# A change to a kernel

A Trainium2 kernel in raw Bass. Each change is traced through the code before it is run; then its result is given, and at the end why.

## The inputs

The reference program's inputs, by name, type and shape:

~~~text
L0_attn_a_hidden_states: float32 [4, 512, 128]
L0_attn_a_Wq: float32 [128, 128]
L0_attn_a_Wk: float32 [128, 128]
L0_attn_a_Wv: float32 [128, 128]
L0_attn_a_Wo: float32 [128, 128]
L0_attn_a_norm_w: float32 [16]
L0_attn_b_W_Q: float32 [128, 128]
L0_attn_b_W_K: float32 [128, 128]
L0_attn_b_W_V: float32 [128, 128]
L0_ffn_Wqkv: float32 [6, 128, 3072]
L0_ffn_q_scale: float32 [6, 64]
L0_ffn_k_scale: float32 [6, 64]
L0_ffn_Wo: float32 [6, 1024, 128]
L0_ffn_ln_g: float32 [6, 128]
L0_ffn_ln_b: float32 [6, 128]
L0_ffn_W1: float32 [6, 128, 682]
L0_ffn_b1: float32 [6, 682]
L0_ffn_W2: float32 [6, 341, 128]
L0_ffn_b2: float32 [6, 128]
~~~

## The kernel

This version passes the check below. Parts that the changes do not touch are left out, as marked.

~~~python
LOG = {}
import numpy as np
def build_hybrid(nc, x_in, tabs, wa, wb, wf, out):
    import math
    from contextlib import ExitStack
    import concourse.bass as bass
    from concourse import mybir
    F32, BF16 = mybir.dt.float32, mybir.dt.bfloat16
    ALU, ACT, AX = mybir.AluOpType, mybir.ActivationFunctionType, mybir.AxisListType
    C = 128
    B, N = 4, 512
    TOK = B * N
    DEPTH, HEADS, DH, WIN = 6, 16, 64, 32
    HQ = 4
    QUADS = HEADS // HQ
    TILES = N // 128
    FF = 341
    FFC = [128, 128, FF - 256]
    EPS = 1e-5
    AH, AD = 8, 16
    LN2 = math.log(2.0)
    ctx = ExitStack()
    with ctx:
        def sb(name, shape, dt=F32, scope=ctx):
            return scope.enter_context(nc.sbuf_tensor(name, shape, dt))
        def sem(name, scope=ctx):
            return scope.enter_context(nc.semaphore(name))
        class Signal:
            def __init__(self, name, per=1, count=1, ahead=0):
                self.sem, self.per, self.count, self.ahead = sem(name), per, count, ahead
        class Steps:
            def __init__(self, eng, step, used=((1, 0),)):
                self.eng, self.step = eng, step
                self.known = {} if isinstance(step, int) else {(m, c): eng.snap(step * m + c) for m, c in used}
            def count(self, sig, at=0):
                key = (sig.count * sig.per, (at + 1 + sig.ahead - sig.count) * sig.per)
                if isinstance(self.step, int):
                    assert self.step * key[0] + key[1] > 0
                    return self.step * key[0] + key[1]
                if key not in self.known:
                    LOG.setdefault(str(self.eng.engine), set()).add(key)
                    self.known[key] = self.eng.snap(self.step * key[0] + key[1])
                return self.known[key]
        ps = ctx.enter_context(nc.psum_tensor("ps", [128, 8, 512], F32))
        xT = sb("xT", [C, TOK])
        zT = sb("zT", [C, TOK])
# ... lines 47 to 50 left out
        def stage_a():
            scope = ExitStack()
            with scope:
                def t(name, shape):
                    return sb("a_" + name, shape, scope=scope)
# ... lines 56 to 62 left out
                S = {n: Signal("a_" + n) for n in (
# ... lines 64 to 69 left out
                def _(sp):
                    parts = [(xT[:, :], x_in), (mean_w[:, :], tabs["mean_w"]), (ident[:, :], tabs["ident"]),
                             (wq[:, :], wa["wq"]), (wk[:, :], wa["wk"]), (wv[:, :], wa["wv"]), (wo[:, :], wa["wo"]),
                             (headmask[:, :], tabs["headmask"]), (blockmask[:, :], tabs["blockmask"]),
                             (causal[:, :], tabs["causal"]), (nw[:, :], wa["nw"])]
                    sp.sem_inc(S["z"].sem, 1)
                    for dst, src in parts:
                        sp.dma_start(dst, src).then_inc(loaded, 16)
                    n_loaded[0] += 16 * len(parts)
                @block.tensor
                def _(pe):
                    pe.wait_ge(loaded, 16 * 11)
                    with pe.Fori(0, B) as b:
                        with pe.Fori(0, TILES) as i:
# ... lines 84 to 88 left out
                            nc.tensor.matmul(ps[:, 1, 0:128], mean_w[:, :], sq[:, :], start=True, stop=True).then_inc(S["var"].sem, 1)
                            pe.wait_ge(S["xn"].sem, now.count(S["xn"]))
                            nc.tensor.matmul(ps[:, 2, 0:128], wq[:, :], xn[:, :], start=True, stop=True)
                            nc.tensor.matmul(ps[:, 2, 128:256], wk[:, :], xn[:, :], start=True, stop=True)
                            nc.tensor.matmul(ps[:, 2, 256:384], xn[:, :], wv[:, :], start=True, stop=True)
                            nc.tensor.matmul(ps[:, 2, 384:512], xn[:, :], wk[:, :], start=True, stop=True).then_inc(S["prj"].sem, 1)
                            pe.wait_ge(S["prj_sb"].sem, now.count(S["prj_sb"]))
                            pe.wait_ge(S["kz"].sem, now.count(S["kz"]))
# ... lines 97 to 113 left out
                            pe.wait_ge(S["x"].sem, now.count(S["x"]))
                            nc.tensor.matmul(ps[:, 0, 0:128], mean_w[:, :], xT[:, cols], start=True, stop=True).then_inc(S["mean2"].sem, 1)
                            pe.wait_ge(S["sq2"].sem, now.count(S["sq2"]))
                            nc.tensor.matmul(ps[:, 1, 0:128], mean_w[:, :], sq[:, :], start=True, stop=True).then_inc(S["var2"].sem, 1)
                @block.scalar
                def _(act):
                    act.preload_act_table_set("natural_log_exp_and_others")
                    with act.Fori(0, B * TILES) as n:
# ... lines 122 to 124 left out
                        act.wait_ge(S["var"].sem, now.count(S["var"]))
                        nc.scalar.activation(rstd[:, :], ps[:, 1, 0:128], ACT.Ln, bias=EPS).then_inc(S["lnv"].sem, 1)
                        act.wait_ge(S["lnv"].sem, now.count(S["lnv"]))
                        nc.scalar.activation(rstd[:, :], rstd[:, :], ACT.Exp, scale=-0.5).then_inc(S["rstd"].sem, 1)
                        act.wait_ge(S["prj"].sem, now.count(S["prj"]))
                        nc.scalar.activation(prj[:, :], ps[:, 2, :], ACT.Copy).then_inc(S["prj_sb"].sem, 1)
# ... lines 131 to 142 left out
                        act.wait_ge(S["var2"].sem, now.count(S["var2"]))
                        nc.scalar.activation(rstd[:, :], ps[:, 1, 0:128], ACT.Ln, bias=EPS).then_inc(S["lnv2"].sem, 1)
                        act.wait_ge(S["lnv2"].sem, now.count(S["lnv2"]))
                        nc.scalar.activation(rstd[:, :], rstd[:, :], ACT.Exp, scale=-0.5).then_inc(S["rstd2"].sem, 1)
                @block.vector
                def _(dve):
                    dve.wait_ge(loaded, 16 * 11)
                    reset = sem("a_reset", scope)
                    with dve.Fori(0, B) as b:
# ... lines 152 to 154 left out
                        with dve.Fori(0, TILES) as i:
# ... lines 156 to 160 left out
                            dve.wait_ge(S["mean"].sem, now.count(S["mean"]))
                            nc.vector.tensor_tensor(xc[:, :], xT[:, cols], ps[:, 0, 0:128], ALU.subtract).then_inc(S["xc"].sem, 1)
                            dve.wait_ge(S["rstd"].sem, now.count(S["rstd"]))
                            nc.vector.tensor_tensor(xn[:, :], xc[:, :], rstd[:, :], ALU.mult).then_inc(S["xn"].sem, 1)
                            dve.wait_ge(S["prj_sb"].sem, now.count(S["prj_sb"]))
                            nc.vector.tensor_tensor_scan(zc[:, :], prj[:, 128:256], prj[:, 128:256], carry[:, :], ALU.add, ALU.bypass).then_inc(S["zc"].sem, 1)
                            nc.vector.tensor_tensor(kz[:, :, :], prj[:, 128:256].unsqueeze(1).broadcast_to([C, AH, 128]),
                                                    headmask[:, :].unsqueeze(2).broadcast_to([C, AH, 128]), ALU.mult).then_inc(S["kz"].sem, 1)
                            dve.wait_ge(S["zc"].sem, now.count(S["zc"]))
                            nc.vector.tensor_copy(carry[:, :], zc[:, 127:128]).then_inc(S["carry"].sem, 1)
                            nc.vector.tensor_tensor(qz[:, :], prj[:, 0:128], zc[:, :], ALU.mult).then_inc(S["qz"].sem, 1)
                            dve.wait_ge(S["s"].sem, now.count(S["s"]))
                            nc.vector.tensor_tensor(st[:, :, :], ps[:, 3:5, :].rearrange("p a (h q) -> p (a h) q", q=128),
                                                    causal[:, :].unsqueeze(1).broadcast_to([128, AH, 128]), ALU.mult).then_inc(S["st"].sem, 1)
                            dve.wait_ge(S["den1"].sem, now.count(S["den1"]))
                            nc.vector.tensor_scalar_max(den[:, :], den[:, :], 1.0).then_inc(S["denmax"].sem, 1)
                            nc.vector.tensor_tensor(upd[:, :], ps[:, 6, 0:128], blockmask[:, :], ALU.mult).then_inc(S["upd"].sem, 1)
                            dve.wait_ge(S["upd"].sem, now.count(S["upd"]))
                            dve.wait_ge(S["o"].sem, now.count(S["o"]))
                            nc.vector.tensor_tensor(state[:, :], state[:, :], upd[:, :], ALU.add).then_inc(S["state"].sem, 1)
                            dve.wait_ge(S["denmax"].sem, now.count(S["denmax"]))
                            nc.vector.reciprocal(den[:, :], den[:, :]).then_inc(S["rden"].sem, 1)
                            dve.wait_ge(S["rden"].sem, now.count(S["rden"]))
                            nc.vector.tensor_tensor(o[:, :].rearrange("p (h d) -> p h d", d=AD), ps[:, 5, 0:128].rearrange("p (h d) -> p h d", d=AD),
                                                    den[:, :].unsqueeze(2).broadcast_to([128, AH, AD]), ALU.mult).then_inc(S["on"].sem, 1)
                            dve.wait_ge(S["osq"].sem, now.count(S["osq"]))
                            nc.vector.tensor_reduce(ss[:, :], osq[:, :].rearrange("p (h d) -> p h d", d=AD), AX.X, ALU.add).then_inc(S["ss"].sem, 1)
                            dve.wait_ge(S["rr"].sem, now.count(S["rr"]))
                            nc.vector.tensor_tensor(o[:, :].rearrange("p (h d) -> p h d", d=AD), o[:, :].rearrange("p (h d) -> p h d", d=AD),
                                                    ss[:, :].unsqueeze(2).broadcast_to([128, AH, AD]), ALU.mult).then_inc(S["on2"].sem, 1)
                            dve.wait_ge(S["on2"].sem, now.count(S["on2"]))
                            nc.vector.tensor_tensor(o[:, :].rearrange("p (h d) -> p h d", d=AD), o[:, :].rearrange("p (h d) -> p h d", d=AD),
                                                    nw[:, :].unsqueeze(1).broadcast_to([128, AH, AD]), ALU.mult).then_inc(S["on3"].sem, 1)
                            dve.wait_ge(S["y"].sem, now.count(S["y"]))
                            nc.vector.tensor_tensor(xT[:, cols], xT[:, cols], ps[:, 7, 128:256], ALU.add).then_inc(S["x"].sem, 1)
                            dve.wait_ge(S["mean2"].sem, now.count(S["mean2"]))
                            nc.vector.tensor_tensor(xc[:, :], xT[:, cols], ps[:, 0, 0:128], ALU.subtract).then_inc(S["xc2"].sem, 1)
                            dve.wait_ge(S["rstd2"].sem, now.count(S["rstd2"]))
                            dve.wait_ge(S["state"].sem, now.count(S["state"]))
                            dve.wait_ge(S["carry"].sem, now.count(S["carry"]))
                            nc.vector.tensor_tensor(zT[:, cols], xc[:, :], rstd[:, :], ALU.mult).then_inc(S["z"].sem, 1)
        PAD = WIN
        NORM_FLOOR_INV = 1e12
        PRE = 24
        STEPS = DEPTH * B
        NJ = 3
        NO, SS, FB = (3, 4), (5, 6), 7
        def per_quad(name, per=1, ahead=0):
            return Signal(name, per, QUADS, ahead)
        ORDER = ([("qk", 0, i) for i in range(4)] + [("qk", 1, i) for i in range(4)] + [("v", 0, i) for i in range(TILES)]
# ... lines 211 to 229 left out
        wo_ready, fs_done = Signal("wo_ready"), Signal("fs_done", 2)
        F = {n: Signal("f_" + n) for n in ("x1", "mean", "xc", "sq", "var", "lnv", "rstd", "xn", "xa", "w2")}
        x2 = Signal("x2", 1, 1, 4)
        gate_ready, val_ready = Signal("gate_ready", 1, 3), Signal("val_ready", 1, 3)
        gate_done, val_done = Signal("gate_done", 1, 3), Signal("val_done", 1, 3, ahead=3)
        w_qkv = [Signal(f"w_qkv{g}", 32) for g in range(QUADS)]
        w_out, w_ff = Signal("w_out", 16), Signal("w_ff", 64)
        GRANTED = [xs_done, *qk_read, n_ready, rope_q, rope_k, s_ready, s_sub, p_tr, t_dma, *o_ready, *o_read, x2, val_done]
        SP_USES = [(1, -1), (1, 1), (1, 3), (2, -1), (2, 0), *((4, c) for c in range(-3, 2))]
        PE_USES = [(1, -1), (1, 2), *((2, c) for c in range(-2, 1)), (3, -5), (3, -4), (3, -3), (3, 0), *((4, c) for c in range(-4, 2)),
                   (32, 0), (64, -64), (64, -32), *((256, 64 * c) for c in range(-4, 1))]
        ACT_USES = [(1, -1), (2, -1), (2, 0), (3, -5), (3, -4), (3, -3), *((4, c) for c in range(-3, 2))]
        POOL_USES = [*((4, c) for c in range(-4, 1)), *((16, c) for c in range(-12, 1, 4))]
        DVE_USES = [(1, -1), (3, -5), (3, -4), (3, -3), *((4, c) for c in range(-4, 2)), *((8, c) for c in range(-6, 1, 2)),
                    *((256, 64 * c) for c in range(-4, 0))]
        def stage_ffn(phase):
            scope = ExitStack()
            with scope:
                def t(name, shape, dt=F32):
                    return sb(f"f{phase}_" + name, shape, dt, scope=scope)
# ... lines 250 to 266 left out
                N_CONST, N_ZERO = 7 * 16, 5
                block = scope.enter_context(nc.Block())
                L0, FIRST = phase * DEPTH, phase * STEPS
                def bank(*which):
                    return ps[:, ORDER.index(which) % NJ, :]
                def window(tile, i):
                    return 128 * tile + WIN * i
                def steps_of(eng, step):
                    step(FIRST, False, True)
                    with eng.Fori(FIRST + 1, FIRST + STEPS) as s:
                        step(s, True, True)
                    step(FIRST + STEPS, True, False)
                @block.sync
                def _(sp):
# ... lines 281 to 283 left out
                    def load_qkv(at):
                        for g in range(QUADS):
                            sp.dma_start(wqkv[:, g], wf["wqkv"][bass.ds(at, 1), :, g].rearrange("l c q n -> (l c) q n")).then_inc(w_qkv[g].sem, 16)
                            sp.dma_start(pa[:, g], wf["pa"][bass.ds(at, 1)].rearrange("l c n -> (l c) n")).then_inc(w_qkv[g].sem, 16)
                    def load_out(at):
                        sp.dma_start(wout[:, :, :], wf["wout"][bass.ds(at, 1)].rearrange("l (k p) n -> p (l k) n", p=128)).then_inc(w_out.sem, 16)
                    def load_ff(at):
                        sp.dma_start(w1[:, :], wf["w1"][bass.ds(at, 1)].rearrange("l c n -> (l c) n")).then_inc(w_ff.sem, 16)
                        sp.dma_start(w2[:, 0:2, :], wf["w2"][bass.ds(at, 1), 0:256].rearrange("l (k p) n -> p (l k) n", p=128)).then_inc(w_ff.sem, 16)
                        sp.dma_start(w2[0:FFC[2], 2, :], wf["w2"][bass.ds(at, 1), 256:FF].rearrange("l p n -> (l p) n")).then_inc(w_ff.sem, 16)
                        sp.dma_start(pf[:, :], wf["pf"][bass.ds(at, 1)].rearrange("l c n -> (l c) n")).then_inc(w_ff.sem, 16)
                    sp.wait_ge(zeroed, N_ZERO)
                    sp.dma_start(xs[0:64, :], zT[0:64, 0:N]).then_inc(xs_first, 16)
                    sp.dma_start(xs[64:128, 1:N], zT[64:128, 0:N - 1]).then_inc(xs_first, 16)
                    load_qkv(0)
                    for dst, src in ((ones[:, :], tabs["headsum"]), (tan2[:, :, :], tabs["tan2"]), (cos2[:, :, :], tabs["cos2"]),
# ... lines 300 to 304 left out
                    def step(s, prev, cur, new_layer=None):
# ... lines 306 to 310 left out
                        for k in range(QUADS):
# ... lines 312 to 318 left out
                            if k == 3 and cur:
                                sp.wait_ge(x2.sem, now.count(x2, -3))
                                sp.wait_ge(qk_ready[3].sem, now.count(qk_ready[3], 3))
                                sp.dma_start(xs[0:64, :], zT[0:64, bass.ds(next_col, N)]).then_inc(xs_done.sem, 16)
                                sp.dma_start(xs[64:128, 1:N], zT[64:128, bass.ds(next_col, N - 1)]).then_inc(xs_done.sem, 16)
                            if k == 3 and new_layer is not None:
                                sp.wait_ge(wo_ready.sem, now.count(wo_ready, -1))
                                load_out(new_layer)
                            if cur:
# ... lines 328 to 342 left out
                    def later_sequences(first):
                        with sp.Fori(1, B) as b:
                            step(first + b, True, True)
# ... lines 346 to 352 left out
                def _(pe):
                    def step(s, prev, cur):
# ... lines 355 to 357 left out
                        def bank_free(*which):
# ... lines 359 to 369 left out
                            elif kind == "gate":
                                pe.wait_ge(gate_done.sem, now.count(gate_done, i + 3 * (at - 1)))
                            else:
                                pe.wait_ge(val_done.sem, now.count(val_done, i + 3 * (at - 1)))
                        def project(g):
                            pe.wait_ge(w_qkv[g].sem, layer.count(w_qkv[g]))
                            for i in range(4):
                                bank_free("qk", g, i)
                                nc.tensor.matmul(bank("qk", g, i), wqkv[:, g, i, :], xs[:, :], start=True, stop=True).then_inc(qk_ready[i].sem, 1)
                        def project_v(i):
                            pe.wait_ge(w_qkv[2 * i + 1].sem, layer.count(w_qkv[2 * i + 1]))
                            for tile in range(TILES):
                                bank_free("v", i, tile)
                                nc.tensor.matmul(bank("v", i, tile), xs[:, 128 * tile:128 * tile + 128], wqkv[:, 2 * i:2 * i + 2, 4:6, :],
                                                 start=True, stop=True).then_inc(v_ready[tile].sem, 1)
                        def norms(g):
                            pe.wait_ge(sq_sum.sem, now.count(sq_sum, g))
                            for i in range(2):
                                pe.wait_ge(o_read[i].sem, now.count(o_read[i], g - 3))
                            for i in range(2):
                                last = nc.tensor.matmul(ps[:, NO[i], :], ones[:, :], sq[:, 2 * i, :], start=True, stop=True)
                            last.then_inc(n_ready.sem, 1)
                        def scores(g):
                            pe.wait_ge(s_sub.sem, now.count(s_sub, g - 1))
                            for j in range(2):
                                last = nc.tensor.matmul(ps[:, SS[j], :], identb[:, :], mask[:, j, :], start=True, stop=False, skip_group_check=True)
                            pe.wait_ge(rope_q.sem, now.count(rope_q, g))
                            pe.wait_ge(k_dma.sem, now.count(k_dma, g))
                            for tile in range(TILES):
                                for i in range(4):
                                    w0 = window(tile, i)
                                    rows = slice(32 * i, 32 * i + 32)
                                    for a in range(2):
                                        last = nc.tensor.matmul(ps[rows, SS[tile // 2], 256 * (tile % 2):256 * (tile % 2) + 256],
                                                                ab[:, g % 2, a, w0:w0 + WIN], kb[:, a, :, w0:w0 + 2 * WIN],
                                                                start=False, stop=a == 1, skip_group_check=True, tile_position=(0, 32 * i))
                            last.then_inc(s_ready.sem, 1)
                        def values(g):
                            at = g + 2 if cur else -1
                            pe.wait_ge(n_log.sem, now.count(n_log, at))
                            if not cur and g == -1:
                                for i in range(2):
                                    pe.wait_ge(o_read[i].sem, now.count(o_read[i], g - 1))
                            pe.wait_ge(vs_dma.sem, now.count(vs_dma, g // 2))
                            pe.wait_ge(t_dma.sem, now.count(t_dma, g))
                            for pair in range(2):
                                for tile in range(TILES):
                                    for h in (2 * pair, 2 * pair + 1):
                                        rows = slice(64 * (h % 2), 64 * (h % 2) + 64)
                                        for blk, val in ((0, vs), (1, v)):
                                            c0 = ((tile * HQ + h) * 2 + blk) * WIN
                                            d0 = 256 * (g % QUADS) + 64 * h
                                            last = nc.tensor.matmul(ps[rows, NO[pair], 128 * tile:128 * tile + 128],
                                                                    val[:, tile, d0:d0 + 64], tb[:, :, c0:c0 + WIN],
                                                                    start=blk == 0, stop=blk == 1, tile_position=(0, 64 * (h % 2)))
                                last.then_inc(o_ready[pair].sem, 1)
                        f = ps[:, FB, :]
                        def project_out(g):
                            if g == 0:
                                pe.wait_ge(x2.sem, now.count(x2, -2))
                                pe.wait_ge(w_out.sem, before.count(w_out))
                            for i in range(2):
                                pe.wait_ge(o_read[i].sem, now.count(o_read[i], g - QUADS))
                                last = nc.tensor.matmul(f, wout[:, 2 * g + i, :], ot[:, 2 * g + i, :], start=g + i == 0, stop=g + i == QUADS)
                            if g == QUADS - 1:
                                last.then_inc(wo_ready.sem, 1)
                        def hidden(kind, first, ready):
                            for j in range(3):
                                m = FFC[j]
                                bank_free(kind, -1, j)
                                nc.tensor.matmul(bank(kind, -1, j)[0:m], w1[:, first + 128 * j:first + 128 * j + m], fn[:, :],
                                                 start=True, stop=True).then_inc(ready.sem, 1)
                        if cur:
                            if not prev:
                                pe.wait_ge(xs_first, 32)
                            pe.wait_ge(xs_done.sem, now.count(xs_done, -1))
                            project(0)
                        if prev:
                            scores(-1)
                        if cur:
                            norms(0)
                        if prev:
                            project_out(0)
                            project_out(1)
                            values(-2)
                        if cur:
                            project(1)
                            scores(0)
                            norms(1)
                            project_v(0)
                        if prev:
                            project_out(2)
                            values(-1)
                        if cur:
                            project(2)
                        if prev:
                            project_out(3)
                        if cur:
                            scores(1)
                        if prev:
                            pe.wait_ge(fs_done.sem, now.count(fs_done, -1))
                            nc.tensor.matmul(f, mean_w[:, :], fs[:, :], start=True, stop=True).then_inc(F["mean"].sem, 1)
                        if cur:
                            norms(2)
                            project_v(1)
                        if prev:
                            pe.wait_ge(F["sq"].sem, now.count(F["sq"], -1))
                            nc.tensor.matmul(f, mean_w[:, :], fq[:, :], start=True, stop=True).then_inc(F["var"].sem, 1)
                        if cur:
                            values(0)
                        if prev:
                            pe.wait_ge(w_ff.sem, before.count(w_ff))
                            pe.wait_ge(F["xa"].sem, now.count(F["xa"], -1))
                            hidden("gate", FF, gate_ready)
                        if cur:
                            project(3)
                            scores(2)
                            norms(3)
                        if prev:
                            hidden("val", 0, val_ready)
                        if cur:
                            values(1)
                        if prev:
                            pe.wait_ge(val_done.sem, now.count(val_done, 2 - 3))
                            for j in range(3):
                                m = FFC[j]
# ... lines 496 to 504 left out
                def _(act):
                    def step(s, prev, cur):
                        now = Steps(act, s + 1, ACT_USES)
                        def evacuate(g):
                            act.wait_ge(n_ready.sem, now.count(n_ready, g - 1))
                            act.wait_ge(s_ready.sem, now.count(s_ready, g - 2))
                            for i in range(4):
                                act.wait_ge(qk_ready[i].sem, now.count(qk_ready[i], g))
                                nc.scalar.activation(sq[:, i, :], bank("qk", g, i), ACT.Square).then_inc(sq_done.sem, 1)
                                nc.scalar.activation(ab[:, g % 2, i, :], bank("qk", g, i), ACT.Identity, scale=pa[:, g, i:i + 1]).then_inc(qk_read[i].sem, 1)
                        def evacuate_v(i):
                            act.wait_ge(o_ready[1].sem, now.count(o_ready[1], 2 * i + 1 - QUADS))
                            for tile in range(TILES):
                                act.wait_ge(v_ready[tile].sem, now.count(v_ready[tile], i))
                                nc.scalar.activation(v[:, tile, 512 * i:512 * i + 512], bank("v", i, tile), ACT.Copy).then_inc(v_read[tile].sem, 1)
                        def inverse_norms(g):
                            act.wait_ge(rope_q.sem, now.count(rope_q, g - 1))
                            act.wait_ge(rope_k.sem, now.count(rope_k, g - 1))
                            act.wait_ge(n_ready.sem, now.count(n_ready, g))
                            nc.scalar.activation(rn[:, :, :], ps[:, 3:5, :], ACT.Ln, scale=2.0 ** PRE).then_inc(n_log.sem, 1)
                            act.wait_ge(n_log.sem, now.count(n_log, g))
                            nc.scalar.activation(rn[:, :, :], rn[:, :, :], ACT.Exp, scale=-0.5).then_inc(n_inv.sem, 1)
                        def exponentials(g):
                            act.wait_ge(s_sub.sem, now.count(s_sub, g))
                            nc.scalar.activation(p[:, g % 2, :], p[:, g % 2, :], ACT.Exp).then_inc(p_exp.sem, 1)
                        def evacuate_out(g):
                            for pair in range(2):
                                act.wait_ge(o_ready[pair].sem, now.count(o_ready[pair], g))
                                nc.scalar.activation(ot[:, 2 * (g % QUADS) + pair, :], ps[:, NO[pair], :], ACT.Copy).then_inc(o_read[pair].sem, 1)
                        if cur:
                            evacuate(0)
                            inverse_norms(0)
                        if prev:
                            exponentials(-1)
                            evacuate_out(-2)
                        if cur:
                            evacuate(1)
                            inverse_norms(1)
                            exponentials(0)
                            evacuate_v(0)
                        if prev:
                            evacuate_out(-1)
                        if cur:
                            evacuate(2)
                        if prev:
                            act.wait_ge(F["x1"].sem, now.count(F["x1"], -1))
                            nc.scalar.activation(fs[0:64, :], x1[0:64, :], ACT.Copy).then_inc(fs_done.sem, 1)
                            nc.scalar.activation(fs[64:128, 1:N], x1[64:128, 0:N - 1], ACT.Copy).then_inc(fs_done.sem, 1)
                            act.wait_ge(F["xc"].sem, now.count(F["xc"], -1))
                            nc.scalar.activation(fq[:, :], fc[:, :], ACT.Square).then_inc(F["sq"].sem, 1)
                        if cur:
                            inverse_norms(2)
                            exponentials(1)
                            evacuate_v(1)
                        if prev:
                            act.wait_ge(F["var"].sem, now.count(F["var"], -1))
                            nc.scalar.activation(fq[:, :], ps[:, FB, :], ACT.Ln, bias=EPS).then_inc(F["lnv"].sem, 1)
                            act.wait_ge(F["lnv"].sem, now.count(F["lnv"], -1))
                            nc.scalar.activation(fq[:, :], fq[:, :], ACT.Exp, scale=-0.5).then_inc(F["rstd"].sem, 1)
                            act.wait_ge(F["xn"].sem, now.count(F["xn"], -1))
                            nc.scalar.activation(fn[:, :], fc[:, :], ACT.Identity, bias=pf[:, 1:2], scale=pf[:, 0:1]).then_inc(F["xa"].sem, 1)
                        if cur:
                            evacuate_out(0)
                        if prev:
                            for j in range(3):
                                m = FFC[j]
                                act.wait_ge(gate_ready.sem, now.count(gate_ready, j - 3))
                                nc.scalar.activation(hid[0:m, j, :], bank("gate", -1, j)[0:m], ACT.Gelu, bias=pf[0:m, 3 + j:4 + j]).then_inc(gate_done.sem, 1)
                            act.preload_act_table_set("natural_log_exp_and_others")
                        if cur:
                            evacuate(3)
                            inverse_norms(3)
                            exponentials(2)
                            evacuate_out(1)
                    act.preload_act_table_set("natural_log_exp_and_others")
                    act.wait_ge(masked, 3)
                    act.wait_ge(zeroed, N_ZERO)
                    steps_of(act, step)
                @block.gpsimd
                def _(pool):
                    def step(s, prev, cur):
                        now = Steps(pool, s + 1, POOL_USES)
                        for k in range(QUADS):
                            if cur:
                                pool.wait_ge(sq_done.sem, now.count(sq_done, 4 * k + 3))
                                nc.gpsimd.tensor_tensor(sq[:, 0:3:2, :], sq[:, 0:3:2, :], sq[:, 1:4:2, :], ALU.add).then_inc(sq_sum.sem, 1)
                                pool.wait_ge(r_done.sem, now.count(r_done, k))
                                pool.wait_ge(gain.sem, now.count(gain, k))
                                nc.gpsimd.tensor_tensor(ab[:, k % 2, 0:2, :], u[:, 0:2, :], rn[:, 0:1, :].broadcast_to([128, 2, N]), ALU.mult).then_inc(rope_q.sem, 1)
                            if cur if k else prev:
                                g = k - 1
                                pool.wait_ge(p_inv.sem, now.count(p_inv, g))
                                prow = p[:, g % 2, :].rearrange("p (n k) -> p n k", k=64)
                                nc.gpsimd.tensor_tensor(prow, prow, rs[:, :].unsqueeze(2).broadcast_to([128, 16, 64]), ALU.mult).then_inc(p_norm.sem, 1)
                    nc.gpsimd.memset(kb[:, :, :, :], 0.0).then_inc(zeroed, 1)
                    nc.gpsimd.memset(vs[0:WIN, 0, :], 0.0).then_inc(zeroed, 1)
                    steps_of(pool, step)
                @block.vector
                def _(dve):
                    def step(s, prev, cur):
                        now = Steps(dve, s + 1, DVE_USES)
                        cols = slice(N * ((s - 1) % B), N * ((s - 1) % B) + N) if not (prev and cur) else bass.ds(((s - 1) & (B - 1)) * N, N)
                        f = ps[:, FB, :]
                        for k in range(QUADS):
                            if cur:
                                for i in range(4):
                                    dve.wait_ge(qk_read[i].sem, now.count(qk_read[i], k))
                                dve.wait_ge(rope_q.sem, now.count(rope_q, k - 1))
                                dve.wait_ge(rope_k.sem, now.count(rope_k, k - 1))
                                for a in range(2):
                                    nc.vector.tensor_tensor(u[:, a:4:2, :], ab[:, k % 2, 1 - a:4:2, :], tan2[:, a:a + 1, :].broadcast_to([128, 2, N]),
                                                            ALU.mult).then_inc(u_done.sem, 1)
                                dve.wait_ge(u_done.sem, now.count(u_done, k))
                                nc.vector.tensor_tensor(u[:, :, :], u[:, :, :], ab[:, k % 2, :, :], ALU.add).then_inc(r_done.sem, 1)
                            if k == 2 and prev:
                                dve.wait_ge(wo_ready.sem, now.count(wo_ready, -1))
                                nc.vector.tensor_tensor(x1[:, :], zT[:, cols], f, ALU.add).then_inc(F["x1"].sem, 1)
                            softmax = cur if k else prev
                            g = k - 1
                            prow = p[:, g % 2, :].rearrange("p (n k) -> p n k", k=64)
                            if softmax:
                                srow = ps[:, 5:7, :].rearrange("p a (n k) -> p (a n) k", k=64)
                                dve.wait_ge(s_ready.sem, now.count(s_ready, g))
                                nc.vector.tensor_reduce(mx[:, :], srow, AX.X, ALU.max).then_inc(s_max.sem, 1)
                                dve.wait_ge(s_max.sem, now.count(s_max, g))
                                dve.wait_ge(p_tr.sem, now.count(p_tr, g - 2))
                                nc.vector.tensor_tensor(prow, srow, mx[:, :].unsqueeze(2).broadcast_to([128, 16, 64]), ALU.subtract).then_inc(s_sub.sem, 1)
                            if k == 2 and prev:
                                dve.wait_ge(F["mean"].sem, now.count(F["mean"], -1))
                                nc.vector.tensor_tensor(fc[:, :], fs[:, :], f, ALU.subtract).then_inc(F["xc"].sem, 1)
                            if cur:
                                dve.wait_ge(n_inv.sem, now.count(n_inv, k))
                                nc.vector.scalar_tensor_tensor(out=rn[:, :, :], in0=rn[:, :, :], scalar=NORM_FLOOR_INV / 2 ** (PRE // 2), in1=cos2[:, :, :],
                                                               op0=ALU.min, op1=ALU.mult).then_inc(gain.sem, 1)
                                dve.wait_ge(gain.sem, now.count(gain, k))
                                dve.wait_ge(r_done.sem, now.count(r_done, k))
                                nc.vector.tensor_tensor(ab[:, k % 2, 2:4, :], u[:, 2:4, :], rn[:, 1:2, :].broadcast_to([128, 2, N]), ALU.mult).then_inc(rope_k.sem, 1)
                            if softmax:
                                dve.wait_ge(p_exp.sem, now.count(p_exp, g))
                                nc.vector.tensor_reduce(rs[:, :], prow, AX.X, ALU.add).then_inc(p_sum.sem, 1)
                                dve.wait_ge(p_sum.sem, now.count(p_sum, g))
                                nc.vector.reciprocal(rs[:, :], rs[:, :]).then_inc(p_inv.sem, 1)
                            if k == 2 and prev:
                                dve.wait_ge(F["rstd"].sem, now.count(F["rstd"], -1))
                                nc.vector.tensor_tensor(fc[:, :], fc[:, :], fq[:, :], ALU.mult).then_inc(F["xn"].sem, 1)
                            if softmax:
                                dve.wait_ge(p_norm.sem, now.count(p_norm, g))
                                dve.wait_ge(t_dma.sem, now.count(t_dma, g - 2))
                                nc.vector.transpose(pt[:, g % 2, :], p[:, g % 2, :]).then_inc(p_tr.sem, 1)
                        if prev:
                            for j in range(3):
                                m = FFC[j]
                                dve.wait_ge(gate_done.sem, now.count(gate_done, j - 3))
                                dve.wait_ge(val_ready.sem, now.count(val_ready, j - 3))
                                nc.vector.scalar_tensor_tensor(out=hid[0:m, j, :], in0=bank("val", -1, j)[0:m], scalar=pf[0:m, 6 + j:7 + j],
                                                               in1=hid[0:m, j, :], op0=ALU.add, op1=ALU.mult).then_inc(val_done.sem, 1)
                            dve.wait_ge(F["w2"].sem, now.count(F["w2"], -1))
                            nc.vector.scalar_tensor_tensor(out=zT[:, cols], in0=f, scalar=pf[:, 2:3], in1=x1[:, :], op0=ALU.add, op1=ALU.add).then_inc(x2.sem, 1)
                    nc.vector.memset(xs[64:128, 0:1], 0.0).then_inc(zeroed, 1)
                    nc.vector.memset(fs[64:128, 0:1], 0.0).then_inc(zeroed, 1)
                    nc.vector.memset(tb[:, :, :], 0.0).then_inc(zeroed, 1)
                    dve.wait_ge(consts, N_CONST)
                    nc.vector.tensor_copy(mask[:, 0, :], fq[:, :]).then_inc(masked, 1)
                    nc.vector.tensor_copy(mask[:, 1, :], fn[:, :]).then_inc(masked, 1)
                    nc.vector.tensor_copy(identb[:, :], fc[:, 0:128]).then_inc(masked, 1)
                    dve.wait_ge(masked, 3)
                    dve.wait_ge(zeroed, N_ZERO)
                    steps_of(dve, step)
        def stage_b():
            scope = ExitStack()
            with scope:
                def t(name, shape):
                    return sb("b_" + name, shape, scope=scope)
                wq, wk, wv = (t(n, [C, C]) for n in ("wq", "wk", "wv"))
                wqr, wkr = t("wqr", [C, C]), t("wkr", [C, C])
                qcos, qsin, kcos, ksin, decay = (t(n, [128, N]) for n in ("qcos", "qsin", "kcos", "ksin", "decay"))
                xb, xc, sq, xn = (t(n, [C, N]) for n in ("xb", "xc", "sq", "xn"))
# ... lines 682 to 685 left out
                S = {n: Signal("b_" + n) for n in names}
# ... lines 687 to 689 left out
                USES = [(1, 0), (1, 1), (2, 0), (4, 0)]
                block = scope.enter_context(nc.Block())
                @block.sync
                def _(sp):
                    sp.sem_inc(S["z"].sem, 1)
                    for dst, src in ((wq, wb["wq"]), (wk, wb["wk"]), (wv, wb["wv"]), (qcos, tabs["ret_qcos"]), (qsin, tabs["ret_qsin"]),
                                     (kcos, tabs["ret_kcos"]), (ksin, tabs["ret_ksin"]), (decay, tabs["ret_decay"])):
                        sp.dma_start(dst[:, :], src).then_inc(consts, 16)
                @block.tensor
                def _(pe):
                    pe.wait_ge(turned, 4)
                    with pe.Fori(0, B) as b:
# ... lines 702 to 705 left out
                        nc.tensor.matmul(ps[:, 1, :], mean_w[:, :], sq[:, :], start=True, stop=True).then_inc(S["var"].sem, 1)
                        pe.wait_ge(S["xn"].sem, now.count(S["xn"]))
                        for i, w in enumerate((wq, wqr, wk, wkr)):
                            nc.tensor.matmul(ps[:, 2 + i, :], w[:, :], xn[:, :], start=True, stop=True)
# ... lines 710 to 727 left out
                def _(act):
                    with act.Fori(0, B) as b:
# ... lines 730 to 734 left out
                        act.wait_ge(S["lnv"].sem, now.count(S["lnv"]))
                        nc.scalar.activation(sq[:, :], sq[:, :], ACT.Exp, scale=-0.5).then_inc(S["rstd"].sem, 1)
                        act.wait_ge(S["proj"].sem, now.count(S["proj"]))
                        nc.scalar.activation(v[:, :], ps[:, 6, :], ACT.Copy).then_inc(S["v_sb"].sem, 1)
# ... lines 739 to 745 left out
                def _(dve):
# ... lines 747 to 750 left out
                    with dve.Fori(0, B) as b:
                        now = Steps(dve, b + 1, USES)
                        cols = bass.ts(b, N)
                        dve.wait_ge(S["z"].sem, now.count(S["z"], -1))
                        nc.vector.tensor_tensor(xb[:, :], xT[:, cols], zT[:, cols], ALU.add).then_inc(S["x"].sem, 1)
                        dve.wait_ge(S["mean"].sem, now.count(S["mean"]))
                        nc.vector.tensor_tensor(xc[:, :], xb[:, :], ps[:, 0, :], ALU.subtract).then_inc(S["xc"].sem, 1)
                        dve.wait_ge(S["rstd"].sem, now.count(S["rstd"]))
                        nc.vector.tensor_tensor(xn[:, :], xc[:, :], sq[:, :], ALU.mult).then_inc(S["xn"].sem, 1)
                        dve.wait_ge(S["proj"].sem, now.count(S["proj"]))
                        for i, tab in enumerate((qcos, qsin, kcos, ksin)):
                            nc.vector.tensor_tensor(rope[:, i, :], ps[:, 2 + i, :], tab[:, :], ALU.mult).then_inc(S["rope4"].sem, 1)
                        dve.wait_ge(S["rope4"].sem, now.count(S["rope4"]))
                        for i in range(2):
                            nc.vector.tensor_tensor(qk[:, i, :], rope[:, 2 * i, :], rope[:, 2 * i + 1, :], ALU.add).then_inc(S["qk"].sem, 1)
                        dve.wait_ge(S["scores"].sem, now.count(S["scores"]))
                        for i in range(TILES):
                            nc.vector.tensor_tensor(st[:, i, 128 * i:N], ps[:, 2 + i, 128 * i:N], decay[:, 0:N - 128 * i], ALU.mult).then_inc(S["st"].sem, 1)
                        dve.wait_ge(S["ret"].sem, now.count(S["ret"]))
                        nc.vector.tensor_tensor(xb[:, :], xb[:, :], ps[:, 7, :], ALU.add).then_inc(S["x2"].sem, 1)
                        dve.wait_ge(S["mean2"].sem, now.count(S["mean2"]))
                        nc.vector.tensor_tensor(xc[:, :], xb[:, :], ps[:, 0, :], ALU.subtract).then_inc(S["xc2"].sem, 1)
                        nc.vector.tensor_copy(xT[:, cols], xb[:, :]).then_inc(S["xout"].sem, 1)
                        dve.wait_ge(S["rstd2"].sem, now.count(S["rstd2"]))
                        dve.wait_ge(S["xout"].sem, now.count(S["xout"]))
                        nc.vector.tensor_tensor(zT[:, cols], xc[:, :], sq[:, :], ALU.mult).then_inc(S["z"].sem, 1)
        def finish():
            summed, stored = sem("summed"), sem("stored")
            with nc.Block() as block:
                @block.vector
                def _(dve):
                    for b in range(B):
                        cols = slice(N * b, N * b + N)
                        nc.vector.tensor_tensor(xT[:, cols], xT[:, cols], zT[:, cols], ALU.add).then_inc(summed, 1)
                @block.sync
                def _(sp):
                    for b in range(B):
                        cols = slice(N * b, N * b + N)
                        sp.wait_ge(summed, b + 1)
                        sp.dma_start(out[:, cols], xT[:, cols]).then_inc(stored, 16)
                    sp.wait_ge(stored, 16 * B)
        stage_a()
# ... lines 793 to 796 left out
def constants():
    f = np.float32
    C = 128
# ... lines 800 to 814 left out
    four = lambda a: np.tile(a.T, (4, 1))
# ... lines 816 to 821 left out
    t["mask0"] = np.concatenate([np.tile(first, (1, 4)), np.tile(later, (1, 4))], 1)
    t["mask1"] = np.tile(later, (1, 8))
# ... lines 824 to 834 left out
def kernel(**inputs):
# ... lines 836 to 840 left out
    def give(name, a):
        a = np.ascontiguousarray(a)
        arrays[name] = a
        return nc.dram_tensor(name, a.shape, _mybir.dt.from_np(a.dtype), kind="ExternalInput").ap()
# ... lines 845 to 847 left out
    wa = {"wq": give("wq", i["L0_attn_a_Wq"].T), "wk": give("wk", i["L0_attn_a_Wk"].T), "wv": give("wv", i["L0_attn_a_Wv"].T),
          "wo": give("wo", i["L0_attn_a_Wo"].T), "nw": give("nw", np.tile(i["L0_attn_a_norm_w"][None, :], (128, 1)))}
# ... lines 850 to 854 left out
    qs, ks = (np.tile(i["L0_ffn_" + n].reshape(6, 1, 2, 32), (1, 4, 1, 1)).transpose(0, 1, 3, 2).reshape(6, 128, 2) for n in ("q_scale", "k_scale"))
# ... lines 856 to 862 left out
    out = nc.dram_tensor("y", (128, 2048), _mybir.dt.float32, kind="ExternalOutput").ap()
# ... lines 864 to 867 left out
~~~

## The check

Each version is built for the chip and then run in the instruction-level simulator with its race detector on. The run must end, and the outputs must be finite and agree with the reference within bounds. A version can fail by a data race, a semaphore race, a deadlock, NaN or inf, wrong values, a read of memory that it has not written, or a refusal by the build. The simulator fills memory that was never written with NaN and refuses most reads of bytes that still belong to an earlier tile.

## Change 1, to the kernel above

~~~diff
--- before.py
+++ after.py
@@ -455,8 +455,8 @@
                         if cur:
                             project(1)
                             scores(0)
+                            project_v(0)
                             norms(1)
-                            project_v(0)
                         if prev:
                             project_out(2)
                             values(-1)
@@ -470,8 +470,8 @@
                             pe.wait_ge(fs_done.sem, now.count(fs_done, -1))
                             nc.tensor.matmul(f, mean_w[:, :], fs[:, :], start=True, stop=True).then_inc(F["mean"].sem, 1)
                         if cur:
+                            project_v(1)
                             norms(2)
-                            project_v(1)
                         if prev:
                             pe.wait_ge(F["sq"].sem, now.count(F["sq"], -1))
                             nc.tensor.matmul(f, mean_w[:, :], fq[:, :], start=True, stop=True).then_inc(F["var"].sem, 1)
@@ -539,9 +539,9 @@
                             evacuate_out(-2)
                         if cur:
                             evacuate(1)
+                            evacuate_v(0)
                             inverse_norms(1)
                             exponentials(0)
-                            evacuate_v(0)
                         if prev:
                             evacuate_out(-1)
                         if cur:
@@ -553,9 +553,8 @@
                             act.wait_ge(F["xc"].sem, now.count(F["xc"], -1))
                             nc.scalar.activation(fq[:, :], fc[:, :], ACT.Square).then_inc(F["sq"].sem, 1)
                         if cur:
+                            evacuate_v(1)
                             inverse_norms(2)
-                            exponentials(1)
-                            evacuate_v(1)
                         if prev:
                             act.wait_ge(F["var"].sem, now.count(F["var"], -1))
                             nc.scalar.activation(fq[:, :], ps[:, FB, :], ACT.Ln, bias=EPS).then_inc(F["lnv"].sem, 1)
@@ -564,6 +563,7 @@
                             act.wait_ge(F["xn"].sem, now.count(F["xn"], -1))
                             nc.scalar.activation(fn[:, :], fc[:, :], ACT.Identity, bias=pf[:, 1:2], scale=pf[:, 0:1]).then_inc(F["xa"].sem, 1)
                         if cur:
+                            exponentials(1)
                             evacuate_out(0)
                         if prev:
                             for j in range(3):
@@ -606,6 +606,9 @@
                         cols = slice(N * ((s - 1) % B), N * ((s - 1) % B) + N) if not (prev and cur) else bass.ds(((s - 1) & (B - 1)) * N, N)
                         f = ps[:, FB, :]
                         for k in range(QUADS):
+                            if k == 2 and prev:
+                                dve.wait_ge(wo_ready.sem, now.count(wo_ready, -1))
+                                nc.vector.tensor_tensor(x1[:, :], zT[:, cols], f, ALU.add).then_inc(F["x1"].sem, 1)
                             if cur:
                                 for i in range(4):
                                     dve.wait_ge(qk_read[i].sem, now.count(qk_read[i], k))
@@ -616,9 +619,6 @@
                                                             ALU.mult).then_inc(u_done.sem, 1)
                                 dve.wait_ge(u_done.sem, now.count(u_done, k))
                                 nc.vector.tensor_tensor(u[:, :, :], u[:, :, :], ab[:, k % 2, :, :], ALU.add).then_inc(r_done.sem, 1)
-                            if k == 2 and prev:
-                                dve.wait_ge(wo_ready.sem, now.count(wo_ready, -1))
-                                nc.vector.tensor_tensor(x1[:, :], zT[:, cols], f, ALU.add).then_inc(F["x1"].sem, 1)
                             softmax = cur if k else prev
                             g = k - 1
                             prow = p[:, g % 2, :].rearrange("p (n k) -> p n k", k=64)
@@ -639,6 +639,13 @@
                                 dve.wait_ge(gain.sem, now.count(gain, k))
                                 dve.wait_ge(r_done.sem, now.count(r_done, k))
                                 nc.vector.tensor_tensor(ab[:, k % 2, 2:4, :], u[:, 2:4, :], rn[:, 1:2, :].broadcast_to([128, 2, N]), ALU.mult).then_inc(rope_k.sem, 1)
+                            if k == 3 and prev:
+                                for j in range(3):
+                                    m = FFC[j]
+                                    dve.wait_ge(gate_done.sem, now.count(gate_done, j - 3))
+                                    dve.wait_ge(val_ready.sem, now.count(val_ready, j - 3))
+                                    nc.vector.scalar_tensor_tensor(out=hid[0:m, j, :], in0=bank("val", -1, j)[0:m], scalar=pf[0:m, 6 + j:7 + j],
+                                                                   in1=hid[0:m, j, :], op0=ALU.add, op1=ALU.mult).then_inc(val_done.sem, 1)
                             if softmax:
                                 dve.wait_ge(p_exp.sem, now.count(p_exp, g))
                                 nc.vector.tensor_reduce(rs[:, :], prow, AX.X, ALU.add).then_inc(p_sum.sem, 1)
@@ -652,12 +659,6 @@
                                 dve.wait_ge(t_dma.sem, now.count(t_dma, g - 2))
                                 nc.vector.transpose(pt[:, g % 2, :], p[:, g % 2, :]).then_inc(p_tr.sem, 1)
                         if prev:
-                            for j in range(3):
-                                m = FFC[j]
-                                dve.wait_ge(gate_done.sem, now.count(gate_done, j - 3))
-                                dve.wait_ge(val_ready.sem, now.count(val_ready, j - 3))
-                                nc.vector.scalar_tensor_tensor(out=hid[0:m, j, :], in0=bank("val", -1, j)[0:m], scalar=pf[0:m, 6 + j:7 + j],
-                                                               in1=hid[0:m, j, :], op0=ALU.add, op1=ALU.mult).then_inc(val_done.sem, 1)
                             dve.wait_ge(F["w2"].sem, now.count(F["w2"], -1))
                             nc.vector.scalar_tensor_tensor(out=zT[:, cols], in0=f, scalar=pf[:, 2:3], in1=x1[:, :], op0=ALU.add, op1=ALU.add).then_inc(x2.sem, 1)
                     nc.vector.memset(xs[64:128, 0:1], 0.0).then_inc(zeroed, 1)
~~~

### Trace

1. Hunks in order.
   - PE first hunk: `project_v(0)` goes before `norms(1)`. It touches the three rotating banks, v_ready, and NO banks 3 and 4.
   - PE second hunk: `project_v(1)` goes before `norms(2)`.
   - ACT first hunk: `evacuate_v(0)` goes before `inverse_norms(1)` and `exponentials(0)`. It touches `v`, v_read and o_ready[1].
   - ACT second and third hunks: `evacuate_v(1)` goes before `inverse_norms(2)`. `exponentials(1)` moves from before the `F["var"]`..`F["xa"]` block to after it. This touches `p`, s_sub and p_exp.
   - DVE first and second hunks: the `x1` addition with its wo_ready wait moves to the head of k == 2.
   - DVE third and fourth hunks: the three val instructions move from after the k loop into k == 3, ahead of the p_exp wait. They touch `hid`, val banks, gate_done, val_ready and val_done.

2. PE and ACT with project_v(0). ORDER begins with qk 0 (0-3), qk 1 (4-7), v 0 (8-11). With NJ = 3, v tile 0 is index 8, bank 2, last held by index 5 (qk 1, i = 1). Tile 3 is index 11, bank 2 again, after tile 0. The body of `bank_free` is partly left out, but the readers to be waited for are `evacuate(1)` and `evacuate_v(0)`. Can PE stall in tile 3 while ACT waits for norms(1)? ACT now runs `evacuate(1)`, then `evacuate_v(0)`, then `inverse_norms(1)`, which is the same order as PE's. That closes it. The order of allocations among projections is also unchanged: project(1), project_v(0), project(2), project_v(1).

3. Is `v` overwritten too early? `evacuate_v(0)` waits o_ready[1] at 2*0+1-4 = -3, which is the previous step's values(1), the last reader of columns 0-511. `evacuate_v(1)` waits at -1, and values(-1) stands in PE before project(2). Values(g) itself waits vs_dma at g // 2, so its completion also covers the shifted copy's read of `v`. Both halves close.

4. NO banks and `rn` around norms(1). norms(1) still waits sq_sum 1 and o_read at -2. `inverse_norms(1)` waits rope_q 0 and rope_k 0 before overwriting `rn`. values(-1) waits n_log at 1, produced by the Ln of inverse_norms(1), and that needs only norms(1), issued earlier on PE. No circle appears.

5. The `x1` move. DVE at k = 2 now waits wo_ready before the qk_read waits. Does project_out(3) need anything from DVE at k = 2? PE reaches it after project(2), whose banks are freed by ACT `evacuate(2)`. That needs n_ready 1 and s_ready 0, both earlier. project_out(3) needs o_read at -1 from `evacuate_out(-1)`, which follows values(-1). values(-1) needs t_dma -1, fed by the k = 0 transpose. `exponentials(0)` ahead on ACT needs s_sub 0 from k = 1. All lie before k = 2, so the wait is met. `fs` is then filled after x1, as before.

6. ACT's middle stretch, for a step with prev and cur, now reads: `evacuate(2)`, wait x1, `fs`, wait xc, Square, `evacuate_v(1)`, `inverse_norms(2)`, wait var, Ln, wait lnv, Exp giving rstd, then
   `act.wait_ge(F["xn"].sem, now.count(F["xn"], -1))`,
   the `fn` activation, and only then `exponentials(1)`.
   Up to var: the PE mean matmul follows scores(1) and `fs`. DVE gives xc at k = 2 after s_sub 1. PE runs project_v(1), then norms(2) (sq_sum 2 from Pool after evacuate(2)), then the var matmul after F sq. So ACT gets as far as rstd.

7. Who produces F xn, and what stands before it? DVE at k = 2, g = 1, softmax = cur:
   `dve.wait_ge(p_exp.sem, now.count(p_exp, g))`,
   the `rs` reduce, `reciprocal`, and after these
   `nc.vector.tensor_tensor(fc[:, :], fc[:, :], fq[:, :], ALU.mult).then_inc(F["xn"].sem, 1)`.
   The diff does not move that block. The third DVE hunk puts only the val block, guarded by k == 3, before the p_exp wait.

8. Numbers. First step, s = 0, prev False: ACT skips the xn wait and runs exponentials 0, 1, 2, so p_exp = 3. Second step, s = 1, step value 2: exponentials(-1) makes 4 and exponentials(0) makes 5. DVE at k = 2 asks for 2*4 + (1+1-4) = 6, taking p_exp as one increment per quad with no `ahead` (its definition is left out, but the next increment is exponentials(1) either way). ACT asks for F xn at 2*1 - 1 = 1, and the semaphore is 0, since no xn was issued in step 0. Increment 6 of p_exp stands after ACT's wait for xn = 1, and the increment of xn stands after DVE's wait for p_exp = 6.

9. Can another instruction meet either wait? `p_exp` is incremented only in `exponentials`, and F xn only at the quoted DVE line. Each wait stands ahead of the other's producer in its own engine's instruction stream. In the earlier ACT order, `exponentials(1)` preceded the var and xn waits, so p_exp 6 arrived first. Now the circle is ACT to DVE to ACT. PE ends up behind it too: after values(0) it waits F xa for the gate matmuls, and xa follows the xn wait on ACT.

10. Remaining place: the val block at k = 3. gate_done comes from the Gelu instructions, and val_ready from `hidden("val", ...)` after scores(2) and norms(3). scores(2) waits s_sub 1 and rope_q 2, both from before. n_inv 3 comes from `inverse_norms(3)`, after evacuate(3) on ACT. None of these needs DVE's later p_exp wait at k = 3. In the final step, cur False, k == 3 and prev still runs the block once. The Pool, left unchanged, waits p_inv per k and adds no new edge. This move by itself closes.

11. Is anything reached before the stall that would fail first? The new accesses in steps 0 and 1 (v writes, NO banks, x1) are ordered by the waits of steps 3 to 5. The left-out lines of SP's `step` cannot supply p_exp or xn to the two blocked engines. The stall occurs on every schedule, in the second step of the first phase at k = 2. The forecast is a deadlock between ACT's wait for F xn and DVE's wait for p_exp.

Verdict before the run: it deadlocks (chance of passing: 2 in 100).

### Result

The version deadlocked.

~~~text
DeadlockException: Deadlock detected!
simulate(): machine quiescent with 14 timeline(s) still parked — deadlock:
  Core 0: DVE waits for ACT, ACT waits for DVE.
  The program has branches, so an instruction said to be still to come may never run.
  Core 0: DVE is stuck at I-2237 (TensorReduce, kernel.py:651): p_exp (Sem132) is 5 and must be >= 6. ACT I-1758 (Activation, kernel.py:529) adds 1 on each pass of its loop, and ACT is stuck in that lo
~~~

## Trying a fix

Steps 7 to 9 found this: the message's `p_exp` at 5, needing 6, is DVE's stalled reduce, and ACT is its producer; the printed text is cut. A repair must issue xn before DVE's p_exp wait, which lets `exponentials(1)` keep its new place.

~~~diff
--- before.py
+++ after.py
@@ -647,4 +647,7 @@
                                     nc.vector.scalar_tensor_tensor(out=hid[0:m, j, :], in0=bank("val", -1, j)[0:m], scalar=pf[0:m, 6 + j:7 + j],
                                                                    in1=hid[0:m, j, :], op0=ALU.add, op1=ALU.mult).then_inc(val_done.sem, 1)
+                            if k == 2 and prev:
+                                dve.wait_ge(F["rstd"].sem, now.count(F["rstd"], -1))
+                                nc.vector.tensor_tensor(fc[:, :], fc[:, :], fq[:, :], ALU.mult).then_inc(F["xn"].sem, 1)
                             if softmax:
                                 dve.wait_ge(p_exp.sem, now.count(p_exp, g))
@@ -652,7 +655,4 @@
                                 dve.wait_ge(p_sum.sem, now.count(p_sum, g))
                                 nc.vector.reciprocal(rs[:, :], rs[:, :]).then_inc(p_inv.sem, 1)
-                            if k == 2 and prev:
-                                dve.wait_ge(F["rstd"].sem, now.count(F["rstd"], -1))
-                                nc.vector.tensor_tensor(fc[:, :], fc[:, :], fq[:, :], ALU.mult).then_inc(F["xn"].sem, 1)
                             if softmax:
                                 dve.wait_ge(p_norm.sem, now.count(p_norm, g))
~~~

DVE now waits only for rstd before xn. ACT reaches rstd through `inverse_norms(2)` and var, and neither needs `exponentials(1)`. The xn increment then frees `fn` and p_exp 6. No count changes, and rstd still covers `fc` and `fq`. The remaining risk is a second fault hidden by the stall, most likely where left-out SP waits meet the earlier `v` writes; the printed waits show none. Chance of passing: 88 in 100.

The patched version passed the check.

The run confirms that the rotated order ends and passes with the change's other moves in place; it was not run on a chip. The patch cures the fault. "A repair must issue xn before DVE's p_exp wait" is too strong: moving `exponentials(1)` ahead of ACT's xn wait also breaks the circle. Given up against the first kernel, in steps with `prev` and `cur`: DVE's quad-1 `rs` reduce can no longer go ahead of rstd; ACT's kept order, with `exponentials(1)` behind the xn wait, already rules that out. The moves were not tested alone.

## Why change 1 failed

The deciding rule, from the code, is that each of the two waits preceded the other's only pending producer in its engine's program. In the first passing kernel, `exponentials(1)` preceded ACT's xn wait, and that order protected DVE's p_exp wait. A chip would hang too (not run); the Trainium skill's page "Debugging Trainium Hangs" names unsatisfiable semaphore waits as a cause.

The trace in hindsight. The forecast was right. Step 8 decided it with its counts, step 7 supplied the position of the xn multiply, and step 9 closed the circle; these steps hold. The message confirms the pair of engines and both p_exp values. Step 4 goes wrong in saying that the Ln "needs only norms(1)": it also waits for rope_q 0 and rope_k 0, and it now stands behind `evacuate_v(0)`, which needs project_v(0). None of these needs values(-1), so the step's conclusion holds.

Step 2 rested on the partly left-out `bank_free` and `ORDER`, step 3 on the left-out lines that signal vs_dma, step 8 on the unprinted definition of p_exp, whose count the message confirms, and step 11 on the left-out SP lines. The patched version keeps the `project_v`, `evacuate_v`, `x1` and val moves and passes, which agrees with steps 2 to 5 and 10 for the moves taken together. The trace named no second fault, and the run showed none.

To carry over. When an instruction is moved from before a wait to after it in one engine's program, find the engine that increments that wait's semaphore, and check whether that increment stands, directly or through other engines, behind a wait for the moved instruction's own increment.
